# A change to a kernel

A Trainium2 kernel in Tile for eight cores. Each change is traced through the code before it is run; then its result is given, and at the end why.

## The inputs

From the reference program:

~~~python
kernel_name = 'mk_seq_preln_d1_jaxref_r8_647397'
~~~

The reference program's inputs, by name, type and shape, before any split over the cores:

~~~text
L0_attn_x: bfloat16 [1, 2048, 128]
L0_attn_W_in: bfloat16 [2564, 128]
L0_attn_dw_weight: bfloat16 [256, 4]
L0_attn_dw_bias: bfloat16 [256]
L0_attn_W_out: bfloat16 [128, 256]
L0_attn_skip: bfloat16 [256]
L0_attn_dt_bias: bfloat16 [4]
L0_attn_theta_raw: bfloat16 [4, 128]
L0_attn_k_raw: bfloat16 [4, 128]
L0_ffn_router_w: bfloat16 [128, 8]
L0_ffn_router_b: bfloat16 [8]
L0_ffn_sw1: bfloat16 [128, 256]
L0_ffn_sb1: bfloat16 [256]
L0_ffn_sw2: bfloat16 [256, 128]
L0_ffn_sb2: bfloat16 [128]
L0_ffn_rw1: bfloat16 [8, 128, 256]
L0_ffn_rb1: bfloat16 [8, 256]
L0_ffn_rw2: bfloat16 [8, 256, 128]
L0_ffn_rb2: bfloat16 [8, 128]
~~~

## The kernel

This version passes the check below. Parts that the changes do not touch are left out, as marked.

~~~python
import numpy as np
import ml_dtypes
import concourse.bass as bass
from concourse import mybir
BF = mybir.dt.bfloat16
H = mybir.dt.float16
F32 = mybir.dt.float32
AF = mybir.ActivationFunctionType
OP = mybir.AluOpType
HB = 0.2
DT_MIN, DT_MAX = 0.0001, 0.1
K_MAX = 0.5
LN_EPS = 1e-5
L2_EPS = 1e-8
NT = 16
NC = 32
NG = 4
def input_shard_spec():
    hd = ("core_a", "core_b")
    return {
        "L0_attn_dw_weight": (hd, None),
        "L0_attn_dw_bias": (hd,),
        "L0_attn_skip": (hd,),
        "L0_attn_dt_bias": (hd,),
        "L0_attn_theta_raw": (hd, "hbm"),
        "L0_attn_k_raw": (hd, "hbm"),
    }
def _consts():
    t = np.arange(128)
    c2, half, tau = t // 64, (t // 32) % 2, t % 32
    blk = (c2[:, None] == c2[None, :]) & (half[:, None] == half[None, :])
    tri = np.where(half[None, :] == 0, t[:, None] >= t[None, :], t[:, None] <= t[None, :]) & blk
    selr = np.zeros((128, 32))
    selr[t, np.where(half == 1, tau, 31 - tau)] = 1
    selm = np.zeros((128, 2, 2))
    selm[t, half, c2] = 1
    ee = np.zeros((128, 64))
    ee[t, t % 64] = 1
    mask = (c2[:, None] == c2[None, :]) & (t[None, :] >= t[:, None])
    mk16 = (t[:, None] % 32 == np.arange(16)[None, :])
    selc = np.zeros((128, 12))
    selc[32, [0, 2, 5, 6, 8]] = [1, -1, 1, 1, -1]
    selc[0, [1, 3, 4, 7, 9]] = [1, -1, -1, 1, -1]
    cf = np.concatenate([selr, selm.reshape(128, 4), ee, mk16, np.eye(128), selc], 1).astype(np.float32)
    ch = np.concatenate([np.eye(128), mask / 16.0, tri, ee], 1).astype(np.float16)
    cb = np.eye(128).astype(ml_dtypes.bfloat16)
    return cf, ch, cb
def kernel(tc, ins, outs):
    nc = tc.nc
    V, S, P, T = nc.vector, nc.scalar, nc.gpsimd, nc.tensor
# ... lines 51 to 57 left out
    with tc.sbuf_pool(name="sb", bufs=1) as sb, \
            tc.sbuf_pool(name="wk", bufs=2) as wk, \
            tc.tile_pool(name="pmm", bufs=3, space=bass.MemoryType.PSUM) as pmm, \
            tc.tile_pool(name="pe_", bufs=2, space=bass.MemoryType.PSUM) as pe_, \
            tc.tile_pool(name="pz", bufs=2, space=bass.MemoryType.PSUM) as pz, \
            tc.tile_pool(name="po", bufs=1, space=bass.MemoryType.PSUM) as po:
        def mm_tile(shape, dt=F32, nm="mm"):
            return pmm.tile(shape, dt, tag="mm", name=nm)
        def sc_tile(shape, dt=F32, nm="sc"):
            return pe_.tile(shape, dt, tag="e", name=nm)
        def z_tile(shape, dt=F32, nm="z"):
            return pz.tile(shape, dt, tag="z", name=nm)
        def o_tile(shape, dt=F32, nm="o"):
            return po.tile(shape, dt, tag="o", name=nm)
        def tsc(eng, o, a, s1, op0=OP.mult, s2=None, op1=None):
            if s2 is None:
                eng.tensor_scalar(out=o, in0=a, scalar1=s1, scalar2=None, op0=op0)
            else:
                eng.tensor_scalar(out=o, in0=a, scalar1=s1, scalar2=s2, op0=op0, op1=op1)
        def tt(eng, o, a, b, op=OP.mult):
            eng.tensor_tensor(out=o, in0=a, in1=b, op=op)
        def stt(eng, o, a, s, b, op0=OP.mult, op1=OP.add):
            eng.scalar_tensor_tensor(out=o, in0=a, scalar=s, in1=b, op0=op0, op1=op1)
        ms = tc.manual_schedule(engines={mybir.EngineType.PE, mybir.EngineType.Activation, mybir.EngineType.DVE, mybir.EngineType.Pool})
        ms.__enter__()
        W = g["W_in"]
        apid = nc.scalar.partition_id()
        ahead = apid // 2
        wdt = sb.tile([128, 1], BF, name="wdt")
        nc.scalar.dma_start(out=wdt[:], in_=W[bass.ds(512 + ahead, 1), :].rearrange("o d -> d o"))
        S.preload_act_table_set("natural_log_exp_and_others")
        cb = sb.tile([128, 128], BF, name="cb")
        nc.sync.dma_start(out=cb[:], in_=cb_d[:, :])
        idb = cb[:, :]
        xin = sb.tile([128, NT, 128], BF, name="xin")
        xv = g["x"][0].rearrange("(k p) d -> p k d", p=128)
        for q in range(4):
            nc.sync.dma_start(out=xin[:, 4 * q:4 * q + 4, :], in_=xv[:, 4 * q:4 * q + 4, :])
        tk = sb.tile([64, 2, 64], BF, name="tk")
        P.dma_start(out=tk[:, 0, :], in_=g["theta_raw"][0].partition_broadcast(64))
        P.dma_start(out=tk[:, 1, :], in_=g["k_raw"][0].partition_broadcast(64))
        cf = sb.tile([128, 256], F32, name="cf")
        nc.sync.dma_start(out=cf[:], in_=cf_d[:, :])
        dtb = sb.tile([128, 1], BF, name="dtb")
        nc.sync.dma_start(out=dtb[:], in_=g["dt_bias"][:].partition_broadcast(128))
        ch = sb.tile([128, 448], H, name="ch")
        nc.sync.dma_start(out=ch[:], in_=ch_d[:, :])
        selr = cf[:, 0:32]
        selm = cf[:, 32:36].rearrange("p (a b) -> p a b", a=2)
        ee = cf[:, 36:100]
        mk16 = cf[:, 100:116]
        idf = cf[:, 116:244]
        selc = cf[:, 244:256]
        idh = ch[:, 0:128]
        cmask = ch[:, 128:256]
        trih = ch[:, 256:384]
# ... lines 114 to 118 left out
        wxn = sb.tile([64, 128], BF, name="wxn")
        P.dma_start(out=wxn[:], in_=W[bass.ds(256 + head * 64, 64), :])
        wbc = sb.tile([128, 4, 128], BF, name="wbc")
        P.dma_start(out=wbc[:], in_=W[bass.ds(516 + head * 512, 512), :].rearrange("(g n) d -> n g d", n=128))
        dww = sb.tile([64, 4], BF, name="dww")
# ... lines 124 to 127 left out
        wn = sb.tile([64, 4, 128], BF, name="wn")
        for gi in range(4):
            nc.sync.dma_start(out=wn[:, gi, :], in_=W[bass.ds(516 + shead * 512 + snh * 64 + gi * 128, 64), :])
        dwb = sb.tile([1, 64], BF, name="dwb")
        nc.sync.dma_start(out=dwb[:], in_=g["dw_bias"][:].unsqueeze(0))
        skb = sb.tile([128, 64], BF, name="skb")
        nc.sync.dma_start(out=skb[:], in_=g["skip"][:].partition_broadcast(128))
        wzn = sb.tile([128, 2, 128], BF, name="wzn")
        nc.sync.dma_start(out=wzn[:], in_=W[0:256, :].rearrange("(k p) d -> p k d", p=128))
        won = sb.tile([128, 256], BF, name="won")
        nc.sync.dma_start(out=won[:], in_=g["W_out"][:, :])
        ones = sb.tile([128, 128], BF, name="ones")
        V.memset(ones[:], 1.0)
        ebase = sb.tile([128, 8], F32, name="ebase")
        V.memset(ebase[:], float(np.e))
        nhalf = sb.tile([128, 2], F32, name="nhalf")
        V.memset(nhalf[:], -0.5)
        XT = sb.tile([128, 4 + 2048], H, name="XT")
        V.memset(XT[:, 0:4], 0.0)
        E = sb.tile([64, 33, 33], F32, name="E")
        V.memset(E[:], 0.0)
        V.memset(E[:, :, 0:1], 1.0)
        FSf = [sb.tile([128, 8, 68], H, name=f"FSf{i}") for i in range(NG)]
        FSg = [sb.tile([128, 8, 68], H, name=f"FSg{i}") for i in range(NG)]
        for i in range(NG):
            V.memset(FSf[i][:, :, 32:34], 1.0)
            V.memset(FSg[i][:, :, 32:34], 0.0)
        WT = sb.tile([128, 9, 128], H, name="WT")
        FT = sb.tile([128, 33], F32, name="FT")
        GT = sb.tile([128, 33], F32, name="GT")
        V.memset(FT[:, 0:2], 1.0)
        V.memset(GT[:, 0:1], 0.0)
        V.memset(GT[:, 1:2], -HB)
        cc = sb.tile([128, 7], F32, name="cc")
        dt2 = sb.tile([128, 64], F32, name="dt2")
        V.memset(dt2[:], 0.0)
        ek = sb.tile([64, 2, 64], F32, name="ek")
        akr = sb.tile([64, 64], F32, name="akr")
        RR = sb.tile([64, NT, 64], F32, name="RR")
        cps = z_tile([128, 8], F32, "cps")
        dps = z_tile([128, 16], F32, "dps")
        xr = sb.tile([128, 2048], BF, name="xr")
        def raw(q):
            tp = mm_tile([128, 4, 128], BF, "tr")
            for j in range(4):
                T.transpose(tp[:, j, :], xin[:, 4 * q + j, :], idb)
            S.copy(xr[:, 512 * q:512 * q + 512], tp[:].rearrange("p a b -> p (a b)"))
        def dtmm(q):
            for j in range(4):
                k = 4 * q + j
                T.matmul(dps[:, k:k + 1], xr[:, 128 * k:128 * k + 128], wdt[:], start=True, stop=True)
        st = sb.tile([128, NT, 6], F32, name="st")
        mean = sb.tile([128, NT], F32, name="mean")
        rstd = sb.tile([128, NT], F32, name="rstd")
        nmr = sb.tile([128, NT], F32, name="nmr")
        xn = sb.tile([128, NT, 128], H, name="xn")
        nsw = sb.tile([128, 2], F32, name="nsw")
        lna = sb.tile([128, NT], F32, name="lna")
        lnb = sb.tile([128, NT], F32, name="lnb")
        def lnstat(lo, hi):
            sl = slice(lo, hi)
            me, mo = st[:, sl, 1], st[:, sl, 4]
            ve, vo = st[:, sl, 2], st[:, sl, 5]
            tt(V, lna[:, sl], me, mo, OP.subtract)
            tt(V, lnb[:, sl], ve, vo, OP.add)
            stt(V, lna[:, sl], lna[:, sl], 0.25, lna[:, sl], OP.mult, OP.mult)
            tsc(V, lnb[:, sl], lnb[:, sl], 1.0 / 128, OP.mult, LN_EPS, OP.add)
            tt(V, mean[:, sl], me, mo, OP.add)
            tt(V, lnb[:, sl], lnb[:, sl], lna[:, sl], OP.add)
            tsc(V, mean[:, sl], mean[:, sl], 0.5)
            S.activation(lnb[:, sl], lnb[:, sl], AF.Ln)
            S.activation(rstd[:, sl], lnb[:, sl], AF.Exp, scale=-0.5)
        def xn_act(k):
            S.activation(xn[:, k, :], xin[:, k, :], AF.Identity, scale=rstd[:, k:k + 1], bias=nmr[:, k:k + 1])
        def xn_dve(k):
            tsc(V, xn[:, k, :], xin[:, k, :], mean[:, k:k + 1], OP.subtract, rstd[:, k:k + 1], OP.mult)
        def xt_T(q):
            tp = sc_tile([128, 4, 128], H, "tp")
            for j in range(4):
                T.transpose(tp[:, j, :], xn[:, 4 * q + j, :], idh)
            return tp
        def xt_copy(q, tp):
            S.copy(XT[:, 4 + 512 * q:516 + 512 * q], tp[:].rearrange("p a b -> p (a b)"))
        raw(0)
        raw(1)
        S.activation(ek[:], tk[:], AF.Exp, scale=-1.0)
        S.activation(ek[:], ek[:], AF.Ln, bias=1.0)
        for k in range(8):
            V.bn_stats(out=st[:, k, :], in_=xin[:, k, :])
        raw(2)
        S.activation(ek[:], ek[:], AF.Exp, scale=-1.0)
        S.activation(akr[0:32, :], ek[0:32, 1, :], AF.Copy, scale=K_MAX)
        S.activation(akr[32:64, :], ek[32:64, 0, :], AF.Square, scale=float(np.pi))
        for k in range(8, 12):
            V.bn_stats(out=st[:, k, :], in_=xin[:, k, :])
        raw(3)
        lnstat(0, 8)
        for q in range(4):
            dtmm(q)
        for i in range(2):
            T.matmul(cps[64 * i:64 * i + 64, 0:6], akr[:], selc[0:64, 6 * i:6 * i + 6], start=True, stop=True, skip_group_check=True)
        T.matmul(cps[:, 6:7], ones[:], wdt[:], start=True, stop=True, skip_group_check=True)
        for k in range(12, 16):
            V.bn_stats(out=st[:, k, :], in_=xin[:, k, :])
        S.copy(nsw[:, 1:2], dtb[:])
        S.activation(nsw[:, 0:1], cps[:, 6:7], AF.Copy, scale=-1.0)
        lnstat(8, 16)
        S.copy(cc[:, 0:6], cps[:, 0:6])
        tsc(P, cc[64:128, 5:6], cc[64:128, 5:6], 0.0, OP.mult, -1.0, OP.add)
        tt(P, RR[:], akr[:].unsqueeze(1).to_broadcast([64, NT, 64]), mk16[0:64].unsqueeze(2).to_broadcast([64, NT, 64]))
        stt(V, nmr[:], mean[:], -1.0, rstd[:], OP.mult, OP.mult)
        cA, ck, cnA, cnk, ccd, cco = (cc[:, i:i + 1] for i in range(6))
        s1 = sb.tile([128, 2], F32, name="s1")
        t1 = sb.tile([128, 16], F32, name="t1")
        t2 = sb.tile([128, 16], F32, name="t2")
        t3 = sb.tile([128, 16], F32, name="t3")
        t4 = sb.tile([128, 16], F32, name="t4")
        def tables(eng):
            m = 1
            while m <= 16:
                Gm, Fm = GT[:, m:m + 1], FT[:, m:m + 1]
                Fr, Gr = FT[:, 1:m + 1], GT[:, 1:m + 1]
                tsc(eng, s1[:, 0:1], Gm, cnA)
                tsc(eng, s1[:, 1:2], Gm, cnk, OP.mult, Fm, OP.add)
                tsc(eng, t1[:, 0:m], Gr, s1[:, 0:1])
                tsc(eng, t2[:, 0:m], Gr, s1[:, 1:2])
                tsc(eng, t3[:, 0:m], Fr, Fm)
                tsc(eng, t4[:, 0:m], Fr, Gm)
                tt(eng, FT[:, m + 1:2 * m + 1], t3[:, 0:m], t1[:, 0:m], OP.add)
                tt(eng, GT[:, m + 1:2 * m + 1], t4[:, 0:m], t2[:, 0:m], OP.add)
                m *= 2
        wnh = sb.tile([64, 4, 128], H, name="wnh")
        By, Bv, Cy, Cv = (wnh[:, i, :] for i in range(4))
        wxh = sb.tile([64, 128], H, name="wxh")
        dwf = sb.tile([64, 4], F32, name="dwf")
        DG = sb.tile([64, 9, 64], H, name="DG")
        dwbh = sb.tile([1, 64], BF, name="dwbh")
        skh = sb.tile([128, 64], F32, name="skh")
        A64, nA64, nk64 = cc[0:64, 0:1], cc[0:64, 2:3], cc[0:64, 3:4]
        P.tensor_copy(out=dwf[:], in_=dww[:])
        P.tensor_copy(out=wnh[:], in_=wn[:])
        P.tensor_copy(out=wxh[:], in_=wxn[:])
        P.tensor_copy(out=dwbh[:], in_=dwb[:])
        tsc(P, skh[:], skb[:], 0.5)
        tsc(P, cc[:, 6:7], cc[:, 0:1], cnk)
        dA, dnA, dnk, dnkA, dn1 = (DG[:, i, :] for i in range(5))
        terms = [
# ... lines 275 to 284 left out
        WXT = sb.tile([128, 4, 64], H, name="WXT")
        GR = sb.tile([128, 2, 128], H, name="GR")
        dth = sb.tile([128, NT], H, name="dth")
        XDT = sb.tile([128, 2048], H, name="XDT")
        u = sb.tile([128, NT, 64], H, name="u")
        nrm = sb.tile([128, 2, NT], F32, name="nrm")
        scu = sb.tile([128, NT], F32, name="scu")
        sku = sb.tile([128, NT, 64], F32, name="sku")
        U = sb.tile([128, NT, 64], H, name="U")
        LD2 = sb.tile([128, NT, 64], H, name="LD2")
        WZT = sb.tile([128, 256], BF, name="WZT")
        WOT = sb.tile([128, 2, 128], BF, name="WOT")
        XTo = sb.tile([128, 256], H, name="XTo")
        sz = sb.tile([128, 2, 256], H, name="sz")
        b1T = sb.tile([128, 2, 9], F32, name="b1T")
        b1n = sb.tile([9, 256], BF, name="b1n")
        PP = sb.tile([64, 33, 33], H, name="PP")
        PTs = sb.tile([33, NC, 2, 32], H, name="PTs")
        TTT = sb.tile([33, 2, 128], H, name="TTT")
        dtT = sb.tile([64, 128], F32, name="dtT")
        def gram():
            gp = sc_tile([128, 2, 128], F32, "gp")
            for i in range(2):
                for j in range(2):
                    T.matmul(gp[:, i, :], wbc[:, 2 * i + j, :], wbc[:, 2 * i + j, :], start=(j == 0), stop=(j == 1))
            S.copy(GR[:], gp[:])
        dt = sb.tile([128, NT], F32, name="dt")
        stt(V, dt[:], mean[:], nsw[:, 0:1], dps[:])
        xn_dve(0)
        xn_dve(1)
        tt(V, dt[:], dt[:], rstd[:])
        gram()
        xn_dve(2)
        tsc(V, dt[:], dt[:], nsw[:, 1:2], OP.add, 20.0, OP.min)
        S.activation(dt[:], dt[:], AF.Exp)
        S.activation(dt[:], dt[:], AF.Ln, bias=1.0)
        xn_dve(3)
        tp0 = xt_T(0)
# ... lines 323 to 325 left out
        xn_dve(4)
        tsc(V, dt[:], dt[:], DT_MIN, OP.max, DT_MAX, OP.min)
        dl = sb.tile([128, 2, NT, 2], F32, name="dl")
        xn_dve(5)
        for hf in range(2):
            tt(V, dl[:, hf, :, :], dt[:].unsqueeze(2).to_broadcast([128, NT, 2]),
               selm[:, hf, :].unsqueeze(1).to_broadcast([128, NT, 2]))
        dcp = z_tile([64, 32], F32, "dcp")
        T.matmul(dcp[:], dl[:].rearrange("p a b c -> p (a b c)"), selr, start=True, stop=True)
        rho = sb.tile([64, 32], F32, name="rho")
        pf = sb.tile([64, 32], F32, name="pf")
        om = sb.tile([64, 32], F32, name="om")
        for k in range(14, 16):
            xn_act(k)
        V.tensor_copy(out=dth[:], in_=dt[:])
        V.tensor_copy(out=dt2[:, 0:16], in_=dt[:])
        tt(V, dt2[:, 32:48], dt[:], dt[:])
        xn_dve(6)
        tsc(V, om[:], dcp[:], -1.0 / HB, OP.mult, 1.0, OP.add)
        xn_dve(7)
        V.reciprocal(out=rho[:], in_=om[:])
        tp1 = xt_T(1)
        xt_copy(1, tp1)
        V.tensor_tensor_scan(out=pf[:], data0=om[:], data1=om[:], initial=1.0, op0=OP.mult, op1=OP.bypass)
        tsc(V, rho[:], rho[:], -1.0, OP.add)
        tables(P)
        nps = o_tile([128, 2, NT], F32, "nps")
        POOL_EN = (3, 5)
        ens, yps = {}, {}
        pairs = [(q, i) for q in range(4) for i in range(2)]
        def yp_mm(x):
            q, i = pairs[x]
            yp = mm_tile([128, 512], F32, "yp")
            T.matmul(yp[:], GR[:, i, :], XT[:, 4 + 512 * q:516 + 512 * q], start=True, stop=True)
            yps[x] = yp
            if x in POOL_EN:
                yc = wk.tile([128, 512], H, name="yc")
                S.copy(yc[:], yp[:])
                yps[x] = yc
        def en_mul(x):
            q, i = pairs[x]
            en = wk.tile([128, 512], H, name="en", bufs=4)
            tt(P if x in POOL_EN else V, en[:], yps[x][:], XT[:, 4 + 512 * q:516 + 512 * q])
            ens[x] = en
        def en_mm(x):
            q, i = pairs[x]
            for j in range(4):
                k = 4 * q + j
                T.matmul(nps[:, i, k:k + 1], ens[x][:, 128 * j:128 * j + 128], ones[:, 0:1], start=True, stop=True, skip_group_check=True)
        def ld(q):
            ldp = mm_tile([128, 4, 64], F32, "ldp")
            T.matmul(ldp[:], dtT[:], RR[:, 4 * q:4 * q + 4, :], start=True, stop=True)
            S.activation(LD2[:, 4 * q:4 * q + 4, :], ldp[:], AF.Ln, bias=1.0)
        def weights(k0):
            ks = list(range(k0, min(k0 + 4, 9)))
            wp = sc_tile([128, 4, 128], F32, "wp")
            for k in ks:
                for h2 in range(2):
                    ts_ = terms[k][h2]
                    for n, (src, dg) in enumerate(ts_):
                        T.matmul(wp[:, k - k0, 64 * h2:64 * h2 + 64], src, dg, start=(n == 0), stop=(n == len(ts_) - 1), skip_group_check=True)
            if k0 == 0:
                S.copy(WT[:, 0:4, :], wp[:])
            elif k0 == 4:
                S.copy(WT[:, 4:6, :], wp[:, 0:2, :])
                S.copy(WT[:, 6, 64:128], wp[:, 2, 64:128])
                S.copy(WT[:, 7, :], wp[:, 3, :])
            else:
                S.copy(WT[:, 8, 0:64], wp[:, 0, 0:64])
        def xdt(q):
            bc = mm_tile([128, 4, 128], F32, "bc")
            for j in range(4):
                k = 4 * q + j
                T.matmul(bc[:, j, :], dth[:, k:k + 1].to_broadcast([128, 128]), idh, start=True, stop=True)
            return lambda: tt(V, XDT[:, 512 * q:512 * q + 512], bc[:].rearrange("p a b -> p (a b)"), XT[:, 4 + 512 * q:516 + 512 * q])
        def conv(q):
            up = mm_tile([128, 8, 64], F32, "up")
            T.matmul(up[:], ones[0:1, 0:128], dwbh[:].unsqueeze(1).to_broadcast([1, 8, 64]), start=True, stop=False, skip_group_check=True)
            for k in range(8):
                tk0 = 4 + 128 * (8 * q + k)
                for j in range(4):
                    T.matmul(up[:, k, :], XT[:, tk0 - 3 + j:tk0 - 3 + j + 128], WXT[:, j, :], start=False, stop=(j == 3), skip_group_check=True)
            S.activation(u[:, 8 * q:8 * q + 8, :], up[:], AF.Silu)
        def fill():
            tp3 = xt_T(3)
            xt_copy(3, tp3)
            yp_mm(0)
            yp_mm(1)
            xn_dve(8)
            yield
            xn_dve(9)
            V.memset(WT[:, 6, 0:64], 0.0)
            V.memset(WT[:, 8, 64:128], 0.0)
            dtp = z_tile([64, 128], F32, "dtp")
            T.transpose(dtp[:], dt2[:], idf)
            S.copy(dtT[:], dtp[:])
            yield
            xn_dve(10)
            yield
            xn_dve(11)
            tp2 = xt_T(2)
            xt_copy(2, tp2)
            nc.sync.dma_start(out=XTo[:], in_=XT[:, bass.ds(4 + spid * 256, 256)])
            yp_mm(2)
            yield
            en_mul(0)
            yield
            en_mul(1)
            en_mm(0)
            yp_mm(3)
            for j in range(4):
                S.activation(DG[:, 5 + j, :], id64, AF.Copy, scale=dwf[:, j:j + 1])
            yield
            en_mul(2)
            yp_mm(6)
            yield
            en_mul(3)
            en_mul(6)
            en_mm(1)
            yp_mm(7)
            yield
            xp = sc_tile([128, 4, 64], F32, "xp")
            for j in range(4):
                T.matmul(xp[:, j, :], wxh[:], DG[:, 5 + j, :], start=True, stop=True)
            S.copy(WXT[:], xp[:])
            yield
            en_mul(7)
            en_mm(2)
            yp_mm(4)
            yield
            yp_mm(5)
            for i, sc_ in ((0, A64), (1, nA64), (2, nk64), (3, cc[0:64, 6:7])):
                S.activation(DG[:, i, :], id64, AF.Copy, scale=sc_)
            S.activation(DG[:, 4, :], id64, AF.Copy, scale=-1.0)
            yield
            en_mul(4)
            en_mul(5)
            en_mm(6)
            en_mm(3)
            ld(0)
            yield
            ld(1)
            en_mm(7)
            yield
            x0 = xdt(0)
            yield
            x0()
            ld(2)
            yield
            ld(3)
            en_mm(4)
            x1 = xdt(1)
            yield
            x1()
            en_mm(5)
            yield
            x2 = xdt(2)
            tsc(V, nrm[:], nps[:], 0.0, OP.max, L2_EPS, OP.add)
            S.activation(nrm[:], nrm[:], AF.Ln)
            S.activation(nrm[:], nrm[:], AF.Exp, scale=-0.5)
            S.preload_act_table_set("silu_and_others")
            yield
            conv(0)
            yield
            x2()
            zt = sc_tile([128, 4, 128], BF, "zt")
            for i in range(2):
                T.transpose(zt[:, i, :], wzn[:, i, :], idb)
                T.transpose(zt[:, 2 + i, :], won[:, 128 * i:128 * i + 128], idb)
            S.copy(WZT[:], zt[:, 0:2, :].rearrange("p a b -> p (a b)"))
            S.copy(WOT[:], zt[:, 2:4, :])
            yield
            tt(V, scu[:], dt[:], nrm[:, 0, :])
            tsc(V, nrm[:, 1, :], nrm[:, 1, :], 16.0)
            zps = mm_tile([128, 2, 256], F32, "zgp")
            for k in range(2):
                T.matmul(zps[:, k, :], XTo[:, 128 * k:128 * k + 128], WZT[:], start=True, stop=True)
            S.activation(sz[:], zps[:], AF.Silu)
            tt(P, U[:, 0:8], u[:, 0:8], scu[:, 0:8].unsqueeze(2).to_broadcast([128, 8, 64]))
            x3 = xdt(3)
            yield
            conv(1)
            S.preload_act_table_set("natural_log_exp_and_others")
            yield
            x3()
            weights(0)
            yield
            weights(4)
            yield
            weights(8)
            tt(P, U[:, 8:16], u[:, 8:16], scu[:, 8:16].unsqueeze(2).to_broadcast([128, 8, 64]))
            yield
        fl = fill()
        batches = {8: (1, 9), 16: (9, 17), 24: (17, 25), 28: (25, 29), 32: (29, 33)}
        def scale(lo, hi):
            n = hi - lo
            tt(V, PP[:, lo:hi, :], E[:, lo:hi, :], pf[:, lo - 1:hi - 1].unsqueeze(2).to_broadcast([64, n, 33]))
        def emm(lo, hi):
            n = hi - lo
            ept = sc_tile([33, 8, 64], H, "ept")
            for i in range(lo, hi):
                T.transpose(ept[:, i - lo, :], PP[:, i, :], id64)
            S.copy(PTs[:, :, 1, lo - 1:hi - 1], ept[:, 0:n, 32:64].rearrange("p s c -> p c s"))
            S.copy(PTs[:, :, 0, 33 - hi:33 - lo].rearrange("p c s -> p s c")[:, ::-1, :], ept[:, 0:n, 0:32])
        for i in range(1, 33):
            stt(V, E[:, i, 1:i + 1], E[:, i - 1, 0:i], rho[:, i - 1:i], E[:, i - 1, 1:i + 1])
            next(fl, None)
            if i in batches and i != 32:
                scale(*batches[i])
            if i in (10, 18, 26):
                emm(i - 9, i - 1)
        for _ in fl:
            pass
        scale(29, 33)
        ttp = sc_tile([33, 2, 128], F32, "ttp")
        for j, tb in enumerate((FT, GT)):
            T.transpose(ttp[:, j, :], tb[:], idf)
        S.copy(TTT[:], ttp[:])
        emm(25, 33)
        tt(P, sku[:], u[:], skh[:].unsqueeze(1).to_broadcast([128, NT, 64]))
        xown = sb.tile([128, 2, 128], BF, name="xown")
        nc.sync.dma_start(out=xown[:], in_=g["x"][0][bass.ds(spid * 256, 256), :].rearrange("(p two) d -> p two d", two=2))
        w1 = sb.tile([128, 9, 256], BF, name="w1")
        w2 = sb.tile([128, 9, 2, 128], BF, name="w2")
# ... lines 550 to 554 left out
        nc.sync.dma_start(out=b1n[0:8, :], in_=g["f_rb1"][:, :])
        nc.sync.dma_start(out=b1n[8:9, :], in_=g["f_sb1"][:].unsqueeze(0))
        b2 = sb.tile([8, 128], BF, name="b2")
        nc.sync.dma_start(out=b2[:], in_=g["f_rb2"][:, :])
        b2s = sb.tile([1, 128], BF, name="b2s")
        nc.sync.dma_start(out=b2s[:], in_=g["f_sb2"][:].unsqueeze(0))
        rw = sb.tile([128, 8], BF, name="rw")
        nc.sync.dma_start(out=rw[:], in_=g["f_router_w"][:, :])
        rb = sb.tile([1, 8], BF, name="rb")
        nc.sync.dma_start(out=rb[:], in_=g["f_router_b"][:].unsqueeze(0))
        ep = sc_tile([128, 2, 2, 32], F32, "ep")
        for fi in range(2):
            T.matmul(ep[:, fi, 1, :], TTT[:, fi, :], PTs[:, :, 1, 31], start=True, stop=True)
            T.matmul(ep[:, fi, 0, :], TTT[:, fi, :], PTs[:, :, 0, 0], start=True, stop=True)
        ef = sb.tile([128, 2, 2, 32], F32, name="ef")
        V.tensor_copy(out=ef[:], in_=ep[:])
        f1, g1 = ef[:, 0, 1, 0:31], ef[:, 1, 1, 0:31]
        f2, g2 = ef[:, 0, 0, 1:32], ef[:, 1, 0, 1:32]
        t_ = sb.tile([128, 10, 31], F32, name="t_")
        Fp, Gp, m1, m2, m3, m4, de, rd, ro, rr = (t_[:, i, :] for i in range(10))
        SC = sb.tile([128, 31, 2], F32, name="SC")
        PSI = [sb.tile([128, 8, 2, 64], H, name=f"PSI{i}") for i in range(4)]
        def trans():
# ... lines 578 to 601 left out
            yield
        def mkpsi(i, eng):
            n = 8 if i < 3 else 7
            for a in range(2):
                tt(eng, PSI[i][:, 0:n, a, :], eeh.unsqueeze(1).to_broadcast([128, n, 64]),
                   SC[:, 8 * i:8 * i + n, a].unsqueeze(2).to_broadcast([128, n, 64]))
        O = sb.tile([128, NT, 64], H, name="O")
        KTs, QTs, KNs, STs = {}, {}, {}, {}
        def psi(c):
            return PSI[c // 8][:, c % 8, :, :].rearrange("p a b -> p (a b)")
        def prod(gi):
            t0 = 512 * gi
            xs = XT[:, 4 + t0:516 + t0]
            xds = XDT[:, t0:t0 + 512]
            xs4 = xs.rearrange("p (c a t) -> p c a t", c=8, a=2)
            xds4 = xds.rearrange("p (c a t) -> p c a t", c=8, a=2)
            for fi, FS in ((0, FSf[gi]), (1, FSg[gi])):
                fp = mm_tile([128, 8, 2, 32], F32, "fp")
                T.matmul(fp[:].rearrange("p c a t -> p (c a t)"), TTT[:, fi, :],
                         PTs[:, 8 * gi:8 * gi + 8, :, :].rearrange("p c a t -> p (c a t)"), start=True, stop=True)
                S.copy(FS[:].rearrange("p c (a t) -> p c a t", a=2)[:, :, :, 0:32], fp[:])
                yield
            lp = mm_tile([128, 4, 128], F32, "lp")
            for j in range(4):
                k = 4 * gi + j
                for a in range(2):
                    T.matmul(lp[64 * a:64 * a + 64, j, :], LD2[:, k, :], trih, start=True, stop=True, skip_group_check=True)
            IV = wk.tile([128, 8, 2, 32], H, name="IV")
            S.activation(IV[:].rearrange("p c a t -> p (c a t)"), lp[:].rearrange("p a b -> p (a b)"), AF.Exp, scale=-1.0)
            yield
            def view(FS, off):
                return FS[:, :, 0:66].rearrange("p c (a t) -> p c a t", a=2)[:, :, :, off:off + 32]
            KT = wk.tile([128, 8, 2, 32], H, name="KT")
            QT = wk.tile([128, 8, 2, 32], H, name="QT")
            for which, dst, off, ihalf in ((0, KT, 0, 0), (1, QT, 1, 1)):
                pa = mm_tile([128, 8, 2, 32], F32, "pa")
                paf = pa[:].rearrange("p c a t -> p (c a t)")
                pb = mm_tile([128, 8, 2, 32], F32, "pb")
                if which == 0:
                    T.matmul(paf, WT[:, 6, :], xds, start=True, stop=False)
                    T.matmul(paf, WT[:, 0, :], xs, start=False, stop=True)
                    T.matmul(pb[:, :, 0, :], WT[:, 8, :], xds4[:, :, 0, :], start=True, stop=False, skip_group_check=True)
                    T.matmul(pb[:, :, 1, :], WT[:, 7, :], xds4[:, :, 1, :], start=False, stop=False, skip_group_check=True)
                    T.matmul(pb[:, :, 0, :], WT[:, 2, :], xs4[:, :, 0, :], start=False, stop=False, skip_group_check=True)
                    T.matmul(pb[:, :, 1, :], WT[:, 1, :], xs4[:, :, 1, :], start=False, stop=True, skip_group_check=True)
                else:
                    T.matmul(paf, WT[:, 3, :], xs, start=True, stop=True)
                    T.matmul(pb[:, :, 0, :], WT[:, 4, :], xs4[:, :, 0, :], start=True, stop=False, skip_group_check=True)
                    T.matmul(pb[:, :, 1, :], WT[:, 5, :], xs4[:, :, 1, :], start=False, stop=True, skip_group_check=True)
                p1 = wk.tile([128, 8, 2, 32], H, name="p1")
                p2 = wk.tile([128, 8, 2, 32], H, name="p2")
                tt(V, p1[:], pa[:], view(FSf[gi], off))
                yield
                tt(V, p2[:], pb[:], view(FSg[gi], off))
                tt(P, dst[:], p1[:], p2[:], OP.add)
                tt(V, dst[:, :, ihalf, :], dst[:, :, ihalf, :], IV[:, :, ihalf, :])
                yield
            if gi < NG - 1:
                mkpsi(gi + 1, P)
            KTf = KT[:].rearrange("p c a t -> p (c a t)")
            QTf = QT[:].rearrange("p c a t -> p (c a t)")
            kp = pe_.tile([128, 4, 128], F32, tag="e", name="kp")
            KN = wk.tile([128, 4, 128], H, name="KN")
            for j in range(4):
                for c2 in range(2):
                    c = 8 * gi + 2 * j + c2
                    if c < NC - 1:
                        T.matmul(kp[64 * c2:64 * c2 + 64, j, :], KTf[:, 128 * j + 64 * c2:128 * j + 64 * c2 + 64], psi(c), start=True, stop=True, skip_group_check=True)
            if gi < NG - 1:
                S.activation(KN[:], kp[:], AF.Copy, scale=1.0 / 16)
            else:
                S.activation(KN[:, 0:3], kp[:, 0:3], AF.Copy, scale=1.0 / 16)
                S.activation(KN[0:64, 3], kp[0:64, 3], AF.Copy, scale=1.0 / 16)
            yield
            sp = sc_tile([128, 4, 128], F32, "sp")
            for j in range(4):
                T.matmul(sp[:, j, :], KTf[:, 128 * j:128 * j + 128], QTf[:, 128 * j:128 * j + 128], start=True, stop=True)
            ST = wk.tile([128, 4, 128], H, name="ST")
            tt(V, ST[:], sp[:], cmask.unsqueeze(1).to_broadcast([128, 4, 128]))
            QTs[gi], KNs[gi], STs[gi] = QTf, KN, ST
            yield
        zb = {}
        def chain(gi):
            QTf, KN, ST = QTs[gi], KNs[gi], STs[gi]
            for j in range(4):
                k = 4 * gi + j
                for c2 in range(2):
# ... lines 689 to 696 left out
                    zn = wk.tile([128, 64], H, tag="zb", bufs=6, name="zb")
# ... lines 698 to 710 left out
        def weave(*gens):
            gens = list(gens)
            while gens:
                for x in list(gens):
                    try:
                        next(x)
                    except StopIteration:
                        gens.remove(x)
# ... lines 719 to 722 left out
        for gi in range(1, NG):
# ... lines 724 to 731 left out
        REC = sb.tile([128, 8, 2, 64], H, name="REC")
# ... lines 733 to 738 left out
        yz = sb.tile([128, 2, 4, 64], H, name="yz")
        yzf = yz[:].rearrange("p k h c -> p k (h c)")
        yp = sc_tile([128, 2, 2, 128], H, "ytp")
        yT = sb.tile([128, 2, 256], H, name="yT")
# ... lines 743 to 747 left out
        V.tensor_copy(out=yT[:], in_=yp[:].rearrange("p i k t -> p i (k t)"))
        x1 = sb.tile([128, 2, 128], F32, name="x1")
        st2 = sb.tile([128, 2, 6], F32, name="st2")
        mv = sb.tile([128, 2, 2], F32, name="mv")
        rs2 = sb.tile([128, 2], F32, name="rs2")
        xn2 = sb.tile([128, 2, 128], H, name="xn2")
        x2p = sc_tile([128, 2, 128], H, "x2p")
        x2T = sb.tile([128, 256], H, name="x2T")
# ... lines 756 to 769 left out
        V.tensor_copy(out=x2T[:], in_=x2p[:].rearrange("p a b -> p (a b)"))
        h1 = sb.tile([128, 9, 2, 256], H, name="h1")
        order = [8, 0, 1, 2, 3, 4, 5, 6, 7]
        def up_proj(e):
            hp = mm_tile([128, 2, 256], F32, "hp")
            for hh in range(2):
                T.matmul(hp[:, hh, :], w1[:, e, 128 * hh:128 * hh + 128], x2T[:], start=True, stop=True)
            for hh in range(2):
                S.activation(h1[:, e, hh, :], hp[:, hh, :], AF.Gelu, bias=b1T[:, hh, e:e + 1])
        rp = pe_.tile([128, 2, 8], F32, tag="e", name="rp")
# ... lines 780 to 784 left out
        lg = sb.tile([128, 2, 8], F32, name="lg")
        V.tensor_copy(out=lg[:], in_=rp[:])
        top = sb.tile([128, 2, 8], F32, name="top")
        ex = sb.tile([128, 2, 8], F32, name="ex")
        sm = sb.tile([128, 2], F32, name="sm")
        wt = sb.tile([128, 2, 8], F32, name="wt")
        wtb = sb.tile([128, 2, 8], H, name="wtb")
# ... lines 792 to 797 left out
        V.reduce_sum(out=sm[:], in_=ex[:], axis=mybir.AxisListType.X)
        V.reciprocal(out=sm[:], in_=sm[:])
# ... lines 800 to 802 left out
        V.tensor_copy(out=wtb[:], in_=wt[:])
# ... lines 804 to 807 left out
        wtT = sb.tile([8, 256], H, name="wtT")
        V.tensor_copy(out=wtT[:], in_=wtp[:])
        yo = sb.tile([128, 2, 128], BF, name="yo")
        fsh = pe_.tile([128, 2, 128], F32, tag="e", name="fsh")
# ... lines 812 to 829 left out
        EV = sb.tile([128, 8, 256], BF, name="EV")
# ... lines 831 to 839 left out
~~~

## The check

Each version is built for the chip and then run in the instruction-level simulator with its race detector on. The run must end, and the outputs must be finite and agree with the reference within bounds. A version can fail by a data race, a semaphore race, a deadlock, NaN or inf, wrong values, a read of memory that it has not written, or a refusal by the build. The simulator fills memory that was never written with NaN and refuses most reads of bytes that still belong to an earlier tile. Tile gives a tile its slot at its first write; tiles of one tag take their slots in the order in which the code first writes them, while other ready work may be reordered; a deadlock over slots is found when the kernel is built.

## Change 1, to the kernel above

~~~diff
--- before.py
+++ after.py
@@ -37,7 +37,7 @@
     ee = np.zeros((128, 64))
     ee[t, t % 64] = 1
     mask = (c2[:, None] == c2[None, :]) & (t[None, :] >= t[:, None])
-    mk16 = (t[:, None] % 32 == np.arange(16)[None, :])
+    mk16 = (t[:, None] % 16 == np.arange(16)[None, :])
     selc = np.zeros((128, 12))
     selc[32, [0, 2, 5, 6, 8]] = [1, -1, 1, 1, -1]
     selc[0, [1, 3, 4, 7, 9]] = [1, -1, -1, 1, -1]
@@ -93,9 +93,9 @@
         xv = g["x"][0].rearrange("(k p) d -> p k d", p=128)
         for q in range(4):
             nc.sync.dma_start(out=xin[:, 4 * q:4 * q + 4, :], in_=xv[:, 4 * q:4 * q + 4, :])
-        tk = sb.tile([64, 2, 64], BF, name="tk")
-        P.dma_start(out=tk[:, 0, :], in_=g["theta_raw"][0].partition_broadcast(64))
-        P.dma_start(out=tk[:, 1, :], in_=g["k_raw"][0].partition_broadcast(64))
+        tk = sb.tile([128, 2, 64], BF, name="tk")
+        P.dma_start(out=tk[:, 0, :], in_=g["theta_raw"][0].partition_broadcast(128))
+        P.dma_start(out=tk[:, 1, :], in_=g["k_raw"][0].partition_broadcast(128))
         cf = sb.tile([128, 256], F32, name="cf")
         nc.sync.dma_start(out=cf[:], in_=cf_d[:, :])
         dtb = sb.tile([128, 1], BF, name="dtb")
@@ -153,17 +153,17 @@
             V.memset(FSf[i][:, :, 32:34], 1.0)
             V.memset(FSg[i][:, :, 32:34], 0.0)
         WT = sb.tile([128, 9, 128], H, name="WT")
-        FT = sb.tile([128, 33], F32, name="FT")
-        GT = sb.tile([128, 33], F32, name="GT")
-        V.memset(FT[:, 0:2], 1.0)
-        V.memset(GT[:, 0:1], 0.0)
-        V.memset(GT[:, 1:2], -HB)
+        FG = sb.tile([128, 2, 33], F32, name="FG")
+        V.memset(FG[:, 0, 0:2], 1.0)
+        V.memset(FG[:, 1, 0:1], 0.0)
+        V.memset(FG[:, 1, 1:2], -HB)
         cc = sb.tile([128, 7], F32, name="cc")
-        dt2 = sb.tile([128, 64], F32, name="dt2")
-        V.memset(dt2[:], 0.0)
-        ek = sb.tile([64, 2, 64], F32, name="ek")
-        akr = sb.tile([64, 64], F32, name="akr")
-        RR = sb.tile([64, NT, 64], F32, name="RR")
+        dt2 = sb.tile([128, 2, 4, NT], H, name="dt2")
+        dsq = sb.tile([128, NT], F32, name="dsq")
+        ek = sb.tile([128, 2, 64], F32, name="ek")
+        akr = sb.tile([128, 64], F32, name="akr")
+        akh = sb.tile([128, 64], H, name="akh")
+        RR = sb.tile([128, NT, 64], H, name="RR")
         cps = z_tile([128, 8], F32, "cps")
         dps = z_tile([128, 16], F32, "dps")
         xr = sb.tile([128, 2048], BF, name="xr")
@@ -216,8 +216,11 @@
             V.bn_stats(out=st[:, k, :], in_=xin[:, k, :])
         raw(2)
         S.activation(ek[:], ek[:], AF.Exp, scale=-1.0)
-        S.activation(akr[0:32, :], ek[0:32, 1, :], AF.Copy, scale=K_MAX)
-        S.activation(akr[32:64, :], ek[32:64, 0, :], AF.Square, scale=float(np.pi))
+        for o in (0, 64):
+            S.activation(akr[o:o + 32, :], ek[o:o + 32, 1, :], AF.Copy, scale=K_MAX)
+            S.activation(akr[o + 32:o + 64, :], ek[o + 32:o + 64, 0, :], AF.Square, scale=float(np.pi))
+        P.tensor_copy(out=akh[:], in_=akr[:])
+        tt(P, akh[64:128, :], akr[64:128, :], akh[64:128, :], OP.subtract)
         for k in range(8, 12):
             V.bn_stats(out=st[:, k, :], in_=xin[:, k, :])
         raw(3)
@@ -225,7 +228,7 @@
         for q in range(4):
             dtmm(q)
         for i in range(2):
-            T.matmul(cps[64 * i:64 * i + 64, 0:6], akr[:], selc[0:64, 6 * i:6 * i + 6], start=True, stop=True, skip_group_check=True)
+            T.matmul(cps[64 * i:64 * i + 64, 0:6], akr[0:64, :], selc[0:64, 6 * i:6 * i + 6], start=True, stop=True, skip_group_check=True)
         T.matmul(cps[:, 6:7], ones[:], wdt[:], start=True, stop=True, skip_group_check=True)
         for k in range(12, 16):
             V.bn_stats(out=st[:, k, :], in_=xin[:, k, :])
@@ -233,28 +236,21 @@
         S.activation(nsw[:, 0:1], cps[:, 6:7], AF.Copy, scale=-1.0)
         lnstat(8, 16)
         S.copy(cc[:, 0:6], cps[:, 0:6])
+        tt(P, RR[:], akh[:].unsqueeze(1).to_broadcast([128, NT, 64]), mk16.unsqueeze(2).to_broadcast([128, NT, 64]))
         tsc(P, cc[64:128, 5:6], cc[64:128, 5:6], 0.0, OP.mult, -1.0, OP.add)
-        tt(P, RR[:], akr[:].unsqueeze(1).to_broadcast([64, NT, 64]), mk16[0:64].unsqueeze(2).to_broadcast([64, NT, 64]))
         stt(V, nmr[:], mean[:], -1.0, rstd[:], OP.mult, OP.mult)
         cA, ck, cnA, cnk, ccd, cco = (cc[:, i:i + 1] for i in range(6))
-        s1 = sb.tile([128, 2], F32, name="s1")
-        t1 = sb.tile([128, 16], F32, name="t1")
-        t2 = sb.tile([128, 16], F32, name="t2")
-        t3 = sb.tile([128, 16], F32, name="t3")
-        t4 = sb.tile([128, 16], F32, name="t4")
+        tS = sb.tile([128, 2, 2], F32, name="tS")
+        tP = sb.tile([128, 2, 2, 16], F32, name="tP")
         def tables(eng):
             m = 1
             while m <= 16:
-                Gm, Fm = GT[:, m:m + 1], FT[:, m:m + 1]
-                Fr, Gr = FT[:, 1:m + 1], GT[:, 1:m + 1]
-                tsc(eng, s1[:, 0:1], Gm, cnA)
-                tsc(eng, s1[:, 1:2], Gm, cnk, OP.mult, Fm, OP.add)
-                tsc(eng, t1[:, 0:m], Gr, s1[:, 0:1])
-                tsc(eng, t2[:, 0:m], Gr, s1[:, 1:2])
-                tsc(eng, t3[:, 0:m], Fr, Fm)
-                tsc(eng, t4[:, 0:m], Fr, Gm)
-                tt(eng, FT[:, m + 1:2 * m + 1], t3[:, 0:m], t1[:, 0:m], OP.add)
-                tt(eng, GT[:, m + 1:2 * m + 1], t4[:, 0:m], t2[:, 0:m], OP.add)
+                eng.tensor_copy(out=tS[:, :, 0], in_=FG[:, :, m])
+                tsc(eng, tS[:, 0, 1:2], FG[:, 1, m:m + 1], cnA)
+                tsc(eng, tS[:, 1, 1:2], FG[:, 1, m:m + 1], cnk, OP.mult, FG[:, 0, m:m + 1], OP.add)
+                tt(eng, tP[:, :, :, 0:m], FG[:, :, 1:m + 1].unsqueeze(1).to_broadcast([128, 2, 2, m]),
+                   tS[:].unsqueeze(3).to_broadcast([128, 2, 2, m]))
+                tt(eng, FG[:, :, m + 1:2 * m + 1], tP[:, :, 0, 0:m], tP[:, :, 1, 0:m], OP.add)
                 m *= 2
         wnh = sb.tile([64, 4, 128], H, name="wnh")
         By, Bv, Cy, Cv = (wnh[:, i, :] for i in range(4))
@@ -301,7 +297,7 @@
         PP = sb.tile([64, 33, 33], H, name="PP")
         PTs = sb.tile([33, NC, 2, 32], H, name="PTs")
         TTT = sb.tile([33, 2, 128], H, name="TTT")
-        dtT = sb.tile([64, 128], F32, name="dtT")
+        dtT = sb.tile([128, 128], H, name="dtT")
         def gram():
             gp = sc_tile([128, 2, 128], F32, "gp")
             for i in range(2):
@@ -338,8 +334,9 @@
         for k in range(14, 16):
             xn_act(k)
         V.tensor_copy(out=dth[:], in_=dt[:])
-        V.tensor_copy(out=dt2[:, 0:16], in_=dt[:])
-        tt(V, dt2[:, 32:48], dt[:], dt[:])
+        tt(V, dsq[:], dt[:], dt[:])
+        V.tensor_copy(out=dt2[:, 0, 0, :], in_=dt[:])
+        V.tensor_copy(out=dt2[:, 0, 2, :], in_=dsq[:])
         xn_dve(6)
         tsc(V, om[:], dcp[:], -1.0 / HB, OP.mult, 1.0, OP.add)
         xn_dve(7)
@@ -348,9 +345,11 @@
         xt_copy(1, tp1)
         V.tensor_tensor_scan(out=pf[:], data0=om[:], data1=om[:], initial=1.0, op0=OP.mult, op1=OP.bypass)
         tsc(V, rho[:], rho[:], -1.0, OP.add)
+        tt(V, dt2[:, 0, 1, :], dt[:], dt2[:, 0, 0, :], OP.subtract)
+        tt(V, dt2[:, 0, 3, :], dsq[:], dt2[:, 0, 2, :], OP.subtract)
         tables(P)
         nps = o_tile([128, 2, NT], F32, "nps")
-        POOL_EN = (3, 5)
+        POOL_EN = (5,)
         ens, yps = {}, {}
         pairs = [(q, i) for q in range(4) for i in range(2)]
         def yp_mm(x):
@@ -414,13 +413,9 @@
             xn_dve(8)
             yield
             xn_dve(9)
-            V.memset(WT[:, 6, 0:64], 0.0)
-            V.memset(WT[:, 8, 64:128], 0.0)
-            dtp = z_tile([64, 128], F32, "dtp")
-            T.transpose(dtp[:], dt2[:], idf)
-            S.copy(dtT[:], dtp[:])
             yield
             xn_dve(10)
+            dtp = None
             yield
             xn_dve(11)
             tp2 = xt_T(2)
@@ -429,65 +424,69 @@
             yp_mm(2)
             yield
             en_mul(0)
+            V.tensor_copy(out=dt2[:, 1], in_=dt2[:, 0])
+            dtp = z_tile([128, 128], H, "dtp")
+            T.transpose(dtp[:], dt2[:].rearrange("p a b k -> p (a b k)"), idh)
+            S.copy(dtT[:], dtp[:])
             yield
             en_mul(1)
+            yp_mm(3)
             en_mm(0)
-            yp_mm(3)
             for j in range(4):
                 S.activation(DG[:, 5 + j, :], id64, AF.Copy, scale=dwf[:, j:j + 1])
             yield
             en_mul(2)
             yp_mm(6)
+            en_mm(1)
             yield
             en_mul(3)
+            yp_mm(7)
+            en_mm(2)
+            yield
             en_mul(6)
-            en_mm(1)
-            yp_mm(7)
-            yield
+            yp_mm(4)
+            en_mm(3)
             xp = sc_tile([128, 4, 64], F32, "xp")
             for j in range(4):
                 T.matmul(xp[:, j, :], wxh[:], DG[:, 5 + j, :], start=True, stop=True)
             S.copy(WXT[:], xp[:])
             yield
             en_mul(7)
-            en_mm(2)
-            yp_mm(4)
-            yield
             yp_mm(5)
+            en_mm(6)
+            yield
+            en_mul(4)
+            x0 = xdt(0)
+            en_mm(7)
             for i, sc_ in ((0, A64), (1, nA64), (2, nk64), (3, cc[0:64, 6:7])):
                 S.activation(DG[:, i, :], id64, AF.Copy, scale=sc_)
             S.activation(DG[:, 4, :], id64, AF.Copy, scale=-1.0)
             yield
-            en_mul(4)
             en_mul(5)
-            en_mm(6)
-            en_mm(3)
+            x1 = xdt(1)
+            en_mm(4)
+            yield
+            x0()
             ld(0)
-            yield
+            en_mm(5)
+            yield
+            x1()
+            x2 = xdt(2)
             ld(1)
-            en_mm(7)
-            yield
-            x0 = xdt(0)
-            yield
-            x0()
-            ld(2)
-            yield
-            ld(3)
-            en_mm(4)
-            x1 = xdt(1)
-            yield
-            x1()
-            en_mm(5)
-            yield
-            x2 = xdt(2)
+            yield
             tsc(V, nrm[:], nps[:], 0.0, OP.max, L2_EPS, OP.add)
             S.activation(nrm[:], nrm[:], AF.Ln)
             S.activation(nrm[:], nrm[:], AF.Exp, scale=-0.5)
+            x2()
+            x3 = xdt(3)
+            ld(2)
+            yield
+            ld(3)
+            x3()
             S.preload_act_table_set("silu_and_others")
             yield
             conv(0)
             yield
-            x2()
             zt = sc_tile([128, 4, 128], BF, "zt")
             for i in range(2):
                 T.transpose(zt[:, i, :], wzn[:, i, :], idb)
@@ -497,22 +496,25 @@
             yield
             tt(V, scu[:], dt[:], nrm[:, 0, :])
             tsc(V, nrm[:, 1, :], nrm[:, 1, :], 16.0)
+            tt(P, U[:, 0:8], u[:, 0:8], scu[:, 0:8].unsqueeze(2).to_broadcast([128, 8, 64]))
+            yield
             zps = mm_tile([128, 2, 256], F32, "zgp")
             for k in range(2):
                 T.matmul(zps[:, k, :], XTo[:, 128 * k:128 * k + 128], WZT[:], start=True, stop=True)
             S.activation(sz[:], zps[:], AF.Silu)
-            tt(P, U[:, 0:8], u[:, 0:8], scu[:, 0:8].unsqueeze(2).to_broadcast([128, 8, 64]))
-            x3 = xdt(3)
             yield
             conv(1)
             S.preload_act_table_set("natural_log_exp_and_others")
             yield
-            x3()
             weights(0)
             yield
             weights(4)
-            yield
             weights(8)
+            yield
+            ttp = sc_tile([33, 2, 128], F32, "ttp")
+            for j in range(2):
+                T.transpose(ttp[:, j, :], FG[:, j, :], idf)
+            S.copy(TTT[:], ttp[:])
             tt(P, U[:, 8:16], u[:, 8:16], scu[:, 8:16].unsqueeze(2).to_broadcast([128, 8, 64]))
             yield
         fl = fill()
@@ -537,10 +539,6 @@
         for _ in fl:
             pass
         scale(29, 33)
-        ttp = sc_tile([33, 2, 128], F32, "ttp")
-        for j, tb in enumerate((FT, GT)):
-            T.transpose(ttp[:, j, :], tb[:], idf)
-        S.copy(TTT[:], ttp[:])
         emm(25, 33)
         tt(P, sku[:], u[:], skh[:].unsqueeze(1).to_broadcast([128, NT, 64]))
         xown = sb.tile([128, 2, 128], BF, name="xown")
@@ -633,7 +631,8 @@
                 return FS[:, :, 0:66].rearrange("p c (a t) -> p c a t", a=2)[:, :, :, off:off + 32]
             KT = wk.tile([128, 8, 2, 32], H, name="KT")
             QT = wk.tile([128, 8, 2, 32], H, name="QT")
-            for which, dst, off, ihalf in ((0, KT, 0, 0), (1, QT, 1, 1)):
+            eng = V if gi == 0 else P
+            for which, dst, off in ((0, KT, 0), (1, QT, 1)):
                 pa = mm_tile([128, 8, 2, 32], F32, "pa")
                 paf = pa[:].rearrange("p c a t -> p (c a t)")
                 pb = mm_tile([128, 8, 2, 32], F32, "pb")
@@ -653,9 +652,14 @@
                 tt(V, p1[:], pa[:], view(FSf[gi], off))
                 yield
                 tt(V, p2[:], pb[:], view(FSg[gi], off))
-                tt(P, dst[:], p1[:], p2[:], OP.add)
-                tt(V, dst[:, :, ihalf, :], dst[:, :, ihalf, :], IV[:, :, ihalf, :])
+                tt(eng, dst[:], p1[:], p2[:], OP.add)
+                if gi == 0:
+                    tt(V, dst[:, :, which, :], dst[:, :, which, :], IV[:, :, which, :])
                 yield
+            if gi > 0:
+                tt(V, KT[:, :, 0, :], KT[:, :, 0, :], IV[:, :, 0, :])
+                yield
+                tt(V, QT[:, :, 1, :], QT[:, :, 1, :], IV[:, :, 1, :])
             if gi < NG - 1:
                 mkpsi(gi + 1, P)
             KTf = KT[:].rearrange("p c a t -> p (c a t)")
~~~

### Trace

**1. Inventory, in diff order.**
- `mk16`: modulus 32 becomes 16.
- `tk`, `ek`, `akr`: 64 partitions become 128. `akh` (fp16) is new, and `RR` is now [128, 16, 64] fp16.
- `FT`/`GT` merge into `FG`; `s1`, `t1`..`t4` become `tS`, `tP`.
- `dt2` becomes [128, 2, 4, 16] fp16 without a memset; `dsq` is new.
- `akr` is filled at partitions 0, 32, 64 and 96, then split into high and low fp16.
- `cps` matmul: stationary operand sliced to `akr[0:64, :]`.
- `RR` is built on 128 partitions and `tables` is rewritten.
- `dtT` and `dtp` become fp16, 128 partitions (tag z).
- `POOL_EN` becomes `(5,)`.
- `fill`: two `V.memset(WT...)` lines leave; tag mm and `en` uses are reordered; `ttp` (tag e) moves in.
- `prod`: the add goes to V or P by `gi`, and the IV multiplies move for `gi > 0`.

**2. Does the fp16 split give the same sum?** `dt2[:, 0]` holds dt high, dt low, dt² high, dt² low. `dt2[:, 1]` copies it, so dtT rows are 0-15, 16-31, 32-47, 48-63 and again from 64. `akh` rows 0-31 hold k high, 32-63 theta² high, 64-95 k low, 96-127 theta² low. `mk16` picks p % 16 == k, so for tile 5 rows 5, 21, 37, 53, 69, 85, 101, 117 contribute: (dt hi + lo)(k hi + lo) + (dt² hi + lo)(theta² hi + lo). A dt² of 1e-8 rounds to zero in fp16, an absolute error near 1e-7 after theta² below 10, which is small beside 1 in `Ln(1 + ...)`. The values hold.

**3. Are all bytes of `dt2`, `akh` and `RR` written?** The four slots `[:, 0, 0..3, :]` are written by V before `tables(P)`, and `V.tensor_copy(out=dt2[:, 1], in_=dt2[:, 0])` precedes the transpose. `akr` gets 0-31, 32-63, 64-95 and 96-127 from the loop over `o`; `P.tensor_copy(out=akh[:], in_=akr[:])` covers all 128 rows, and the subtraction rewrites 64-127 in place from the same elements. That closes the missing memset of `dt2`.

**4. Transpose and matmul operands.** `dtp` is fp16, as are its input and `idh`, matching the page on PSUM in the Trainium skill: a transpose writes the input dtype. 128 unit-step elements pair into aligned words. In `ld` both operands are fp16 with K = 128, and the output is 256 fp32 columns, within one bank.

**5. Does `tables` compute the old recurrence?** `tS[0,0]` = F_m, `tS[1,0]` = G_m, `tS[0,1]` = G_m·cnA, `tS[1,1]` = G_m·cnk + F_m. `tP[x,y,r]` = FG[y,r]·tS[x,y]. Summing y gives F_r·F_m + G_r·G_m·cnA and F_r·G_m + G_r·s. For m = 1 column 2 is written; for m = 4, columns 5-8; for m = 16, columns 17-32. Column 0 and column 1 come from the memsets. All are SBUF operands, legal on GpSimd. Same as before.

**6. Can the mm slots (three) lock?** yp0, yp1, yp2 fill them. `en_mul(0)` precedes yp3, `en_mul(1)` yp6, `en_mul(2)` yp7, `en_mul(3)` yp4, `en_mul(6)` yp5. Then `en_mul(7)` precedes xdt(0), `en_mul(4)` precedes xdt(1), the `yc` copy precedes ld(0), `x0()` precedes xdt(2), and `x1()` precedes ld(1). xdt(3) follows ld(0)'s activation, ld(2) follows `x2()`, ld(3) follows ld(1)'s activation, and conv(0) follows `x3()`. Every releasing instruction is written before the claim that needs it.

**7. The four `en` slots.** Order is 0, 1, 2, 3, 6, 7, 4, 5. `en_mul(6)` needs `en_mm(0)`, two yields earlier; `en_mul(5)` needs `en_mm(3)`, also earlier. `nrm` reads `nps` after 0, 1, 2, 3, 6, 7, 4, 5 have all been multiplied. No cycle.

**8. What do the removed WT memsets leave?** Removed: `V.memset(WT[:, 6, 0:64], 0.0)` and `V.memset(WT[:, 8, 64:128], 0.0)`. The diff has no plus line that writes either range. Remaining printed writers: `S.copy(WT[:, 0:4, :], wp[:])`, `S.copy(WT[:, 4:6, :], ...)`, `S.copy(WT[:, 6, 64:128], ...)`, `S.copy(WT[:, 7, :], ...)` and `S.copy(WT[:, 8, 0:64], ...)`. So plane 6 columns 0-63 and plane 8 columns 64-127 have no printed writer.

**9. Are those halves read?** `prod` with `which == 0` issues `T.matmul(paf, WT[:, 6, :], xds, start=True, stop=False)`, loading all 128 columns as the stationary operand, and `T.matmul(pb[:, :, 0, :], WT[:, 8, :], ...)` does so for plane 8. Both happen already for `gi = 0`. Columns 0-63 of plane 6 feed output partitions 0-63 of `pa`, so the garbage would reach `p1`, `KT` and the outputs. `WT` sits in the bufs=1 pool under its own name, so the bytes are simply never written and hold the NaN fill.

**10. Could a left-out line write them?** Lines left out between the `WT` allocation and this read cover `terms`, a gap after `xt_T(0)` and parts of `trans`; they are unchanged and their content is not visible. The passing version placed the zeros explicitly in `fill`, so nothing printed supports a second writer.

**11. Remaining places.** `ttp` reads `FG` after `tables(P)`, and its copy into `TTT` precedes the readers `ep` and `prod`; tag e is released by each copy. In `prod`, for `gi > 0` the multiplies by `IV` stand before `kp` and `sp`, so the operands are complete there. `chain` is partly left out and is not judged.

**12. Weighing.** Slots, arithmetic and operand rules hold. The first fault met is the first `prod`'s matmul loading `WT[:, 6, :]`, half of which nothing writes; it occurs on every schedule. NaN in the products would follow from the same read, so E is the neighbouring label, but the unwritten read comes first. The forecast is a failure by a read of never-written memory.

Verdict before the run: it reads memory that it has not written, or goes out of bounds (chance of passing: 5 in 100).

### Result

The version read memory that it had not written, or went out of bounds.

~~~text
concourse.bass_interp.WorkerFailure: Worker process crashed during simulation: 1 (exit code 1), 2 (exit code 1), 3 (exit code 1), 4 (exit code 1), 5 (exit code 1), 6 (exit code 1), 7 (exit code 1), 8 (exit code 1)
Worker 1 raised RuntimeError: Attempt to read data for sbuf tensor WT_185 (id: 34) accessed memory that's partially uninitialized
(The other workers' errors are in this exception's `raised`, and on stderr.)
~~~

## Trying a fix

Steps 8 and 9 found this fault. The message names `WT_185`, the tile `WT`, as partially uninitialized: with both `V.memset` lines gone, `WT[:, 6, 0:64]` and `WT[:, 8, 64:128]` have no printed writer, and `prod` loads both planes whole. The two memsets must return before that read.

~~~diff
--- before.py
+++ after.py
@@ -154,4 +154,6 @@
             V.memset(FSg[i][:, :, 32:34], 0.0)
         WT = sb.tile([128, 9, 128], H, name="WT")
+        V.memset(WT[:, 6, 0:64], 0.0)
+        V.memset(WT[:, 8, 64:128], 0.0)
         FG = sb.tile([128, 2, 33], F32, name="FG")
         V.memset(FG[:, 0, 0:2], 1.0)
~~~

The memsets write exactly the two halves that the `S.copy` lines leave out, and stand in V's order long before `prod`. They touch no slot of a rotating tag and add no bytes of SBUF. The copies write disjoint columns. The remaining risk is a second fault behind the first, in the reordered `fill`, the fp16 `ld` path or the left-out lines; the trace found none in the first two. Chance of passing: 85 in 100.

The patched version passed the check.

The run confirms that zeroing the two halves of `WT` is enough for this check, with no second fault behind it; the patched version was not run on a chip. The patch cures the fault and keeps the rest of the change. It gives up only the removal of the two memsets, which V now runs ahead of the `FG` memsets. Their old place in `fill`, after `xn_dve(9)`, would serve too.

## Why change 1 failed

The rule comes from the stated check: unwritten memory holds NaN, and a version can fail by a read of it, as here by a matmul's. Before the change the two memsets in `fill` protected these reads. The zeros belong to the product: the zeroed columns must add nothing to partitions 0-63 of `pa` and 64-127 of `pb`. A chip would be harmed too: whatever bytes lay there would be multiplied by `XDT` and enter `KT`.

The trace in hindsight. The forecast was right, and steps 8 and 9 decided it. Step 7 is false in "two yields earlier": `en_mm(0)` stands in the `en_mul(1)` part, followed by the `en_mul(2)` and `en_mul(3)` parts, so `en_mul(6)` comes three yields later; the conclusion on slots stands. Step 10 lists left-out places but omits the gaps after `w2` is allocated and after `weave`, and it rests on unseen lines; the message settles that none of them had written all of `WT` before the failing read. The slot and arithmetic doubts of steps 2 to 7 are settled, as far as the check goes, by the patched version, which passes with only the memsets added.

To carry over. When a rewrite deletes memsets, list the ranges they wrote and compare each with the remaining writers and with every later read of that buffer, such as a matmul that loads a whole plane.
